# A change to a kernel

A Trainium2 kernel in raw Bass. Each change is traced through the code before it is run; then its result is given, and at the end why.

## The inputs

From the reference program:

~~~python
kernel_name = 'mk_macaron_d1_jaxref_r8_71a774'
~~~

The reference program's inputs, by name, type and shape:

~~~text
L0_attn_x: float32 [2, 2048, 256]
L0_attn_conv_w: float32 [3, 256, 192]
L0_attn_conv_b: float32 [192]
L0_attn_wq: float32 [64, 8, 64]
L0_attn_bq: float32 [8, 64]
L0_attn_wk: float32 [64, 8, 64]
L0_attn_bk: float32 [8, 64]
L0_attn_wv: float32 [64, 8, 64]
L0_attn_bv: float32 [8, 64]
L0_attn_wo: float32 [8, 64, 64]
L0_attn_bo: float32 [64]
L0_attn_proj_w: float32 [64, 256]
L0_attn_proj_b: float32 [256]
L0_ffn_gate_up_proj: float32 [8, 352, 256]
L0_ffn_down_proj: float32 [8, 256, 176]
L0_ffn_router_w: float32 [8, 256]
~~~

## The kernel

This version passes the check below. Parts that the changes do not touch are left out, as marked.

~~~python
from contextlib import ExitStack
import numpy as np
import concourse.bass as bass
from concourse import mybir
ALU = mybir.AluOpType
ACT = mybir.ActivationFunctionType
AX = mybir.AxisListType
F32 = mybir.dt.float32
F32R = mybir.dt.float32r
BF16 = mybir.dt.bfloat16
I32 = mybir.dt.int32
P = 128
BATCH, SEQ, D = 2, 2048, 256
TOKENS = BATCH * SEQ
TILES = TOKENS // P
DC = D // P
E, TOPK = 8, 2
H = 176
GU = 2 * H
HW = H // 2
HC = ((0, HW), (HW, HW))
EW = DC * GU + 2 * D
SLOT_TILES = (TOPK * TOKENS + E * (P - 1)) // P
SLOT_TILES += SLOT_TILES % 2
# ... lines 25 to 30 stand in the diff
GROUPS = TILES // GROUP
BATCHED = 4
EPS = 1e-5
# ... lines 34 to 39 stand in the diff
    def did(self, instruction):
        instruction.then_inc(self.sem, 1)
        self.n += 1
    def wait(self):
        self.eng.wait_ge(self.sem, self.loop + self.n)
    def enter(self, var, per_round):
        self.n0, self.per_round = self.n, per_round
        self.loop = var * per_round
# ... lines 48 to 53 stand in the diff
    with ctx:
        def sb(name, shape, dt=F32):
            return ctx.enter_context(nc.sbuf_tensor(name, shape, dt))
        def pb(name, banks):
            return ctx.enter_context(nc.psum_tensor(name, [P, 512 * banks], F32))
        def sem(name):
            return ctx.enter_context(nc.semaphore(name))
        x_sb = sb("x_sb", [P, TILES * D])
        h_ring = sb("h_ring", [P, GROUP, D])
# ... lines 63 to 75 stand in the diff
        ident_bf = sb("ident_bf", [P, P], BF16)
        before_bf = sb("before_bf", [P, P], BF16)
# ... lines 78 to 84 left out
        zeros = sb("zeros", [P, TILES * E])
        keep = sb("keep", [P, TILES])
        stats = sb("stats", [P, GROUP, 6])
        mv = sb("mv", [P, GROUP, 2])
# ... lines 89 to 106 stand in the diff
        eadj = sb("eadj", [P, E])
        slot = sb("slot", [P, TOPK, TILES])
# ... lines 109 to 152 stand in the diff
        F = pb("F", 1)
        SS = pb("SS", 2)
        G = pb("G", 1)
        loaded = sem("loaded")
        made = sem("made")
# ... lines 158 to 165 stand in the diff
        last = {n: sem(f"last_{n}") for n in "g0 g1 g2 g3 combined gate".split()}
        x_in = [sem(f"x_in{g}") for g in range(GROUPS)]
        R = [dict() for _ in range(2)]
        for L in range(2):
            for n in ("logits", "picked", "diff", "expd", "counted", "tiles", "lanes", "numbered", "tabled", "table", "gate_pool",
                      "staged", "g0", "g1", "g2", "g3", "rowsT", "rowsT_hi", "rowsT_lo", "gu", "silu",
                      "hid", "hidT", "hidT_hi", "hidT_lo",
# ... lines 173 to 181 stand in the diff
        passed_dve = sem("passed_dve")
        passed_pe = sem("passed_pe")
        ENGINES = 5
        block = ctx.enter_context(nc.Block())
        x_rows = x.rearrange("b s d -> (b s) d").rearrange("(i p) d -> p i d", p=P)
        out_rows = out.rearrange("b s d -> (b s) d").rearrange("(i p) d -> p i d", p=P)
        x_view = x_sb[:, :].rearrange("p (i d) -> p i d", d=D)
        w_view = w_lo[:, :].rearrange("p (e n) -> p e n", n=EW)
# ... lines 190 to 204 stand in the diff
            if not isinstance(n, int) or n > 0:
                eng.wait_ge(sem, n)
        FIRST_TURN, LOOP_FROM, LOOP_TO, LAST_TURN = -PRE - 1, 4, TILES - PRE - 1, TILES + POST
        def turns(eng, turn, chain=None, per=0):
            for i in range(FIRST_TURN, LOOP_FROM):
                turn(i, i % 2)
            with eng.Fori(0, (LOOP_TO - LOOP_FROM) // 2) as j:
                if chain:
                    chain.enter(j, per)
                for u in range(2):
                    turn(LOOP_FROM + 2 * j + u, u)
            if chain:
                chain.leave((LOOP_TO - LOOP_FROM) // 2)
            for i in range(LOOP_TO, LAST_TURN):
                turn(i, i % 2)
# ... lines 220 to 228 left out
        def is_tile(s):
# ... lines 230 to 235 stand in the diff
        @block.sync
        def _(sp):
# ... lines 238 to 258 left out
            def store_y(L):
# ... lines 260 to 262 left out
                with sp.Fori(0, SLOT_TILES // RING) as j:
                    for u in range(RING):
                        sp.wait_ge(r["y_sb"], RING * j + u + 1 + 2)
                        sp.dma_start(y_dram[bass.ds((RING * j + u) * P, P), :], y_sb[:, u, :]
                                     ).then_inc(r[f"st{u}"], 16)
                for u in range(RING):
# ... lines 269 to 274 stand in the diff
            store_second()
# ... lines 276 to 285 left out
        def _(pool):
            made_n = [0]
            def const_step(ins):
                ins.then_inc(made, 1)
                made_n[0] += 1
                pool.wait_ge(made, made_n[0])
# ... lines 292 to 305 left out
            const_step(pool.memset(keep[:, :], 1.0))
# ... lines 307 to 319 stand in the diff
                    for p in range(2):
                        pool.wait_ge(r["tiles"], 2 * j + p + 1)
                        for k in range(TOPK):
                            ins = pool.tensor_tensor(
# ... lines 324 to 351 left out
                        pool.sem_inc(z["gate"], 1)
# ... lines 353 to 357 left out
            def attention():
                t = T
                def turn(i, u):
# ... lines 361 to 366 left out
                    if there(b):
# ... lines 368 to 370 left out
                        pool.wait_ge(t["stage"], b + 1)
                        pool.sem_inc(t["gate"], 1)
                        for k in range(TOPK):
                            pool.indirect_dma_start(
# ... lines 375 to 381 stand in the diff
            end_phase(pool, 1)
# ... lines 383 to 392 left out
        def _(a):
            def experts(r):
                a.sem_inc(r["rowsT_hi"], 2)
                a.sem_inc(r["hidT_hi"], 2)
                a.sem_inc(r["y_sb"], 2)
# ... lines 398 to 426 left out
            def attention():
                t = T
                def turn(i, u):
# ... lines 430 to 452 stand in the diff
                        after(a, t["logits"], b)
                        a.activation(hT_sb[:, 0, :], A[:, D:2 * D], ACT.Copy).then_inc(t["hrT_sb"], 1)
                    if there(i + 1):
# ... lines 456 to 458 left out
                        for h in range(NH):
                            e = a.activation(pr[:, q, h, :], SS[:, h * P:(h + 1) * P], ACT.Exp,
# ... lines 461 to 467 stand in the diff
                a.preload_act_table(ACT.Copy)
                with a.Fori(0, TILES // 2) as j:
                    for p in range(2):
                        a.wait_ge(first["transposed"], 2 * j + p + 1)
# ... lines 472 to 474 left out
                a.activation(wtmp[:, 0, :], wtmp[:, 1, :], ACT.Exp).then_inc(r["expd"], 1)
# ... lines 476 to 482 stand in the diff
            experts(R[0])
# ... lines 484 to 491 left out
        def _(v):
            st = Steps(v, dve)
# ... lines 494 to 497 left out
            v.wait_ge(const, 3)
            v.tensor_scalar(erank[:, :], iota_f[:, 0:E], -float(E), None, ALU.add).then_inc(const, 1)
            v.tensor_scalar(number[:, :], iota_f[:, 0:TILES], float(P), part_f[:, 0:1], ALU.mult, ALU.add
# ... lines 501 to 519 stand in the diff
                    for u in range(GROUP):
                        st.did(v.bn_stats(stats[:, u, :], x_tile(GROUP * g + u)))
                    st.wait()
                    v.sem_inc(passed_dve, 1)
                    for u in range(GROUP):
                        st.did(v.bn_aggr(mv[:, u, :], stats[:, u, :]))
# ... lines 526 to 532 stand in the diff
                        if g:
                            v.wait_ge(first["transposed"], GROUP * (g - 1) + u + 1)
                        v.tensor_scalar(h_ring[:, u, :], x_tile(GROUP * g + u), mv[:, u, 0:1],
                                        rstd[:, u:u + 1], ALU.subtract, ALU.mult).then_inc(first["normed"], 1)
            def add_experts(z, t, q, rows_in):
                v.wait_ge(z[f"g{q}"], rows_in)
                for k in range(TOPK):
                    st.did(v.scalar_tensor_tensor(out=x_tile(t), in0=yg[:, q, k, :], scalar=wts[:, k, bass.ds(t, 1)],
                                                  in1=x_tile(t), op0=ALU.mult, op1=ALU.add))
                    st.wait()
                v.sem_inc(z["combined"], 1)
            def last_sum():
                v.sem_inc(last["combined"], PAIRS)
# ... lines 546 to 551 left out
            def route(L, from_psum):
# ... lines 553 to 603 left out
                with v.Fori(0, TILES // BATCHED // 2) as j:
                    for p in range(2):
                        v.wait_ge(r["tabled"], 2 * j + p + 1)
                        at = bass.ds((2 * j + p) * BATCHED, BATCHED)
                        for where, onehot, width, done in ((stile, tile_oh, SLOT_TILES, "tiles"),
                                                           (slane, lane_oh, P, "lanes")):
                            for k in range(TOPK):
                                ins = v.tensor_tensor(
# ... lines 612 to 628 left out
                v.sem_inc(r["hid"], 2)
                v.sem_inc(r["rowsT_lo"], 2)
                v.sem_inc(r["hidT_lo"], 2)
# ... lines 632 to 653 left out
            def attention():
                t = T
                def stats_of(b, col):
                    st.did(v.bn_stats(stats[:, col, :], x_tile(b)))
                    st.wait()
                    v.sem_inc(passed_dve, 1)
                    st.did(v.bn_aggr(mv4[:, col, :], stats[:, col, :]))
                def turn(i, u):
                    if there(i):
                        v.wait_ge(t["exp"], i + 1)
# ... lines 664 to 696 stand in the diff
                        st.did(v.tensor_reduce(nmax[:, q, :], SS[:, :].rearrange("p (h s) -> p h s", s=P), AX.X,
# ... lines 698 to 728 stand in the diff
                        v.tensor_copy(lg[:, bass.ds(b, 1), :].rearrange("p a e -> p (a e)"), G[:, P:P + E]
# ... lines 730 to 739 stand in the diff
            route(0, True)
# ... lines 741 to 751 left out
        def _(pe):
            held_regs = [pe.alloc_register(f"weights_held{u}") for u in range(2)]
            next_regs = [pe.alloc_register(f"weights_next{u}") for u in range(RING)]
            def weights_vo():
# ... lines 756 to 762 stand in the diff
                    pe.wait_ge(z["normed"], t + 1)
# ... lines 764 to 768 left out
                def logits(p, t):
# ... lines 770 to 801 left out
            def experts(r):
# ... lines 803 to 865 left out
                with pe.Fori(0, ROUNDS) as j:
                    at = [held(reg) for reg in held_regs + next_regs]
# ... lines 868 to 873 left out
                at = [held(reg) for reg in held_regs + next_regs]
                for u in range(2, 2 + RING):
                    s = RING * ROUNDS + u
# ... lines 877 to 914 stand in the diff
                            x = pe.transpose(CC[:, h * P:(h + 1) * P], pr[:, u, h, :], ident[:, :])
                        x.then_inc(t["prT"], 1)
# ... lines 917 to 923 stand in the diff
                        x.then_inc(t["xT"], 1)
                    if there(i - POST):
                        b, q = i - POST, (u + POST) % 2
# ... lines 927 to 969 stand in the diff
            pe.wait_ge(const, 5)
            first_router()
# ... lines 972 to 978 stand in the diff
            weights_vo()
            pe.wait_ge(const, 6)
# ... lines 981 to 986 left out
def kernel(**inputs):
# ... lines 988 to 990 left out
    from concourse.bass_utils import run_bass_kernel_spmd as _run
# ... lines 992 to 998 stand in the diff
        "wvT": _np.concatenate([a["L0_attn_wv"].transpose(2, 1, 0), a["L0_attn_bv"].T.reshape(KD, NH, 1)], 2),
# ... lines 1000 to 1021 left out
~~~

## The check

Each version is built for the chip and then run in the instruction-level simulator with its race detector on. The run must end, and the outputs must be finite and agree with the reference within bounds. A version can fail by a data race, a semaphore race, a deadlock, NaN or inf, wrong values, a read of memory that it has not written, or a refusal by the build. The simulator fills memory that was never written with NaN and refuses most reads of bytes that still belong to an earlier tile.

## Change 1, to the kernel above

~~~diff
--- before.py
+++ after.py
@@ -25,6 +25,9 @@
 TAPS, W = 3, 64
 NH, KD = 8, 64
 SCALE = float(KD) ** -0.5
+CW = TAPS * 3 * W + W
+V_AT = TAPS * 2 * W
+V_END = TAPS * 3 * W
 HEAD_AT = [4 * (h % 2) + h // 2 for h in range(NH)]
 PRE, POST = 5, 3
 GROUP = 8
@@ -34,6 +37,12 @@
 MAGIC = 12582912.0
 RSQRT_SEED = float(0x5F3759DF)
 MASKED = -1e9
+class Overlay:
+    def __init__(self, tensor):
+        self.tensor, self.at = tensor, 0
+    def take(self, rows, n, width):
+        first, self.at = self.at, self.at + n * width
+        return self.tensor[0:rows, first:self.at].rearrange("p (n w) -> p n w", w=width)
 class Steps:
     def __init__(self, eng, sem):
         self.eng, self.sem, self.n, self.loop = eng, sem, 0, 0
@@ -48,6 +57,19 @@
     def leave(self, rounds):
         assert self.n == self.n0 + self.per_round, (self.n - self.n0, self.per_round)
         self.n, self.loop = self.n0 + rounds * self.per_round, 0
+NEWTON = 1 + 3 * 4
+def newton(eng, st, va, g, t):
+    st.did(eng.tensor_scalar(g.bitcast(I32), va.bitcast(I32), -0.5, RSQRT_SEED, ALU.mult, ALU.add))
+    st.wait()
+    for _ in range(3):
+        st.did(eng.tensor_tensor(t, g, g, ALU.mult))
+        st.wait()
+        st.did(eng.tensor_tensor(t, t, va, ALU.mult))
+        st.wait()
+        st.did(eng.tensor_scalar(t, t, -0.5, 1.5, ALU.mult, ALU.add))
+        st.wait()
+        st.did(eng.tensor_tensor(g, g, t, ALU.mult))
+        st.wait()
 def macaron_kernel(nc, x, conv_w, conv_b, wq, wk, wvT, wo, bq, bk, bo, proj_w, proj_b, gupT, dpT, rwT,
                    out, h_dram, y_dram):
     ctx = ExitStack()
@@ -63,13 +85,15 @@
         w_lo = sb("w_lo", [P, E * EW])
         w_hi = sb("w_hi", [P, E * EW], F32R)
         rw_sb = sb("rw_sb", [P, DC * E])
-        conv_sb = sb("conv_sb", [P, TAPS * DC, 3 * W])
+        conv_lo = sb("conv_lo", [P, DC, CW], F32R)
+        conv_hi = sb("conv_hi", [P, DC, CW], F32R)
         convb_sb = sb("convb_sb", [P, 2])
-        wq_sb = sb("wq_sb", [W + 1, NH * KD])
-        wk_sb = sb("wk_sb", [W + 1, NH * KD])
+        wqk_lo = sb("wqk_lo", [W + 1, 2, NH * KD], F32R)
+        wqk_hi = sb("wqk_hi", [W + 1, 2, NH * KD], F32R)
         wvT_sb = sb("wvT_sb", [KD, NH, W + 1])
         wo_sb = sb("wo_sb", [KD, NH, W])
-        vo_sb = sb("vo_sb", [W + 1, NH * W])
+        wvo_hi = sb("wvo_hi", [W + 1, NH * W], F32R)
+        wvo_lo = sb("wvo_lo", [W + 1, NH * W], F32R)
         bo_sb = sb("bo_sb", [W, 1])
         proj_sb = sb("proj_sb", [W + 1, D])
         ident = sb("ident", [P, P])
@@ -89,18 +113,21 @@
         var = sb("var", [P, GROUP])
         rstd = sb("rstd", [P, GROUP])
         nt = sb("nt", [P, GROUP])
+        shared = sb("shared", [P, 2752])
+        shared_r = sb("shared_r", [P, 2048], F32R)
         hT_sb = sb("hT_sb", [P, 2, D])
         lg = sb("lg", [P, TILES, E])
-        lg2 = sb("lg2", [P, TILES, E])
-        tmp = sb("tmp", [P, TILES, E])
+        in_routing = Overlay(shared)
+        lg2 = in_routing.take(P, TILES, E)
+        tmp = in_routing.take(P, TILES, E)
         top = sb("top", [P, TOPK, TILES])
         pick = sb("pick", [P, TOPK, TILES])
         oh = sb("oh", [P, TOPK, TILES, E])
         sel_bf = sb("sel_bf", [P, TILES * E], BF16)
         wts = sb("wts", [P, TOPK, TILES])
         wtmp = sb("wtmp", [P, 2, TILES])
-        tot = sb("tot", [P, E, TILES])
-        cum = sb("cum", [P, E, TILES])
+        tot = in_routing.take(P, E, TILES)
+        cum = in_routing.take(P, E, TILES)
         ecnt = sb("ecnt", [P, E])
         etil = sb("etil", [P, E])
         etcum = sb("etcum", [P, E])
@@ -109,44 +136,54 @@
         stile = sb("stile", [P, TOPK, TILES])
         slane = sb("slane", [P, TOPK, TILES])
         slot_i = sb("slot_i", [P, TOPK, TILES], I32)
-        eidw = sb("eidw", [1, SLOT_TILES, E])
+        eidw = in_routing.take(1, SLOT_TILES, E)
         eidf = sb("eidf", [1, SLOT_TILES])
         at_i = sb("at_i", [1, SLOT_TILES + 2], I32)
         pr = sb("pr", [P, 2, NH, P])
         number = sb("number", [P, TILES])
         lane_oh = pr[:, :, :, :].rearrange("p b (k n) s -> p b k n s", k=TOPK)
-        tile_oh = h_ring[:, :, :].rearrange("p i d -> p (i d)")[:, 0:2 * TOPK * BATCHED * SLOT_TILES].rearrange(
-            "p (b k n s) -> p b k n s", b=2, k=TOPK, n=BATCHED)
+        tile_oh = in_routing.take(P, 2 * TOPK * BATCHED, SLOT_TILES).rearrange("p (b k n) s -> p b k n s", b=2, k=TOPK)
         tok_i = sb("tok_i", [P, SLOT_TILES], I32)
         RING = 4
         PAIRS = 4
         stage = sb("stage", [P, 2, RING], I32)
-        rows = sb("rows", [P, RING, D])
-        rowsT_hi = sb("rowsT_hi", [P, 2, D], F32R)
-        rowsT_lo = sb("rowsT_lo", [P, 2, D], F32R)
-        gate = sb("gate", [P, 2, H])
-        hid = sb("hid", [P, 2, H])
-        hidT_hi = sb("hidT_hi", [HW, 2, 2 * P], F32R)
-        hidT_lo = sb("hidT_lo", [HW, 2, 2 * P], F32R)
-        y_sb = sb("y_sb", [P, RING, D])
+        in_experts, in_experts_r = Overlay(shared), Overlay(shared_r)
+        rows = in_experts.take(P, RING, D)
+        rowsT_hi = in_experts_r.take(P, 2, D)
+        rowsT_lo = in_experts_r.take(P, 2, D)
+        gate = in_experts.take(P, 2, H)
+        hid = in_experts.take(P, 2, H)
+        hidT_hi = in_experts_r.take(HW, 2, 2 * P)
+        hidT_lo = in_experts_r.take(HW, 2, 2 * P)
+        y_sb = in_experts.take(P, RING, D)
         cstage = sb("cstage", [P, PAIRS, TOPK], I32)
         yg = sb("yg", [P, PAIRS, TOPK, D])
-        xT = sb("xT", [P, 2, DC, P + TAPS - 1])
-        qT = sb("qT", [W + 1, P])
-        kT = sb("kT", [W + 1, P])
-        vT = sb("vT", [W + 1, P])
-        qh = sb("qh", [P, 512])
-        kh = sb("kh", [P, 512])
-        vo = sb("vo", [P, 2, 512])
+        in_attention, in_attention_r = Overlay(shared), Overlay(shared_r)
+        qh_hi = in_attention_r.take(P, 1, 512)[:, 0, :]
+        qh_lo = in_attention_r.take(P, 1, 512)[:, 0, :]
+        kh_hi = in_attention_r.take(P, 1, 512)[:, 0, :]
+        kh_lo = in_attention_r.take(P, 1, 512)[:, 0, :]
+        vo = in_attention.take(P, 2, 512)
+        prT = in_attention.take(P, NH, P)
+        ha = in_attention.take(P, 2, D)
+        xT_hi = sb("xT_hi", [P, 2, DC, P + TAPS - 1], F32R)
+        xT_lo = sb("xT_lo", [P, 2, DC, P + TAPS - 1], F32R)
+        vtap = sb("vtap", [W, P])
+        qkv = sb("qkv", [W, 3, P])
+        qkv_hi = sb("qkv_hi", [W + 1, 3, P], F32R)
+        qkv_lo = sb("qkv_lo", [W + 1, 3, P], F32R)
         nmax = sb("nmax", [P, 2, NH])
         psums = sb("psums", [P, 2, NH])
         prec = sb("prec", [P, 2, NH])
-        prT = sb("prT", [P, NH, P])
-        mha = sb("mha", [P, W])
         mhaT = sb("mhaT", [W + 1, P])
-        ha = sb("ha", [P, 2, D])
         hr = sb("hr", [P, 2, D])
         mv4 = sb("mv4", [P, 4, 2])
+        var4 = sb("var4", [P, 4])
+        nt4 = sb("nt4", [P, 4])
+        rstd4 = sb("rstd4", [P, 4])
+        shift4 = sb("shift4", [P, 4])
+        conv_in = yg[:, :, :, :].rearrange("p n k d -> p (n k d)")[:, 0:DC * V_END].rearrange("p (c n) -> p c n", c=DC)
+        wqk_in = h_ring[0:W + 1, :, :].rearrange("p i d -> p (i d)")[:, 0:2 * NH * KD].rearrange("p (a n) -> p a n", a=2)
         A = pb("A", 1)
         B = pb("B", 1)
         CC = pb("CC", 2)
@@ -158,8 +195,9 @@
         const = sem("const")
         phase = sem("phase")
         dve = sem("dve")
-        act = sem("act")
+        pool_steps = sem("pool_steps")
         wprep = sem("wprep")
+        late = sem("late")
         high = sem("high")
         low = sem("low")
         first = {n: sem(f"first_{n}") for n in "normed transposed copied stored".split()}
@@ -173,9 +211,10 @@
                       "y", "y_sb", "st0", "st1", "st2", "st3"):
                 R[L][n] = sem(f"r{L}_{n}")
         T = {n: sem(f"a_{n}") for n in (
-            "g0", "g1", "gate", "stage", "combined", "normed", "xT", "hrT", "xT_sb", "hrT_sb", "halo", "qk", "v",
-            "qkv_sb", "qh", "kh", "vh", "qh_sb", "kh_sb", "vo_sb", "scores", "max", "exp", "rec", "norm", "prT",
-            "prT_a", "prT_d", "mha", "mha_sb", "mhaT", "mhaT_sb", "out", "logits", "res", "lg", "routed", "stored0", "stored1")}
+            "g0", "g1", "gate", "stage", "combined", "moments", "rstd", "normed", "xT", "hrT", "xT_hi", "xT_lo",
+            "hrT_sb", "halo", "conv", "qkv", "qkv_hi", "qkv_lo", "qh", "kh", "vh", "qh_hi", "kh_hi", "heads", "vo",
+            "scores", "max", "exp", "rec", "norm", "prT", "prT_even", "prT_odd", "mha", "mhaT", "out", "logits", "res",
+            "lg", "routed", "stored0", "stored1")}
         written = sem("written")
         rw_in = sem("rw_in")
         final = sem("final")
@@ -190,15 +229,20 @@
         loads = [(w_view[:, :, 0:DC * GU], gupT)]
         loads += [(w_view[0:HW, :, DC * GU + c * D:DC * GU + (c + 1) * D], dpT[o:o + w, :, :])
                   for c, (o, w) in enumerate(HC)]
-        loads += [(conv_sb[:, :, :], conv_w), (convb_sb[:, 0:1], conv_b[0:2 * W, :]),
-                  (convb_sb[0:W, 1:2], conv_b[2 * W:3 * W, :]), (wq_sb[0:W, :], wq), (wq_sb[W:W + 1, :], bq),
-                  (wk_sb[0:W, :], wk), (wk_sb[W:W + 1, :], bk), (wvT_sb[:, :, :], wvT),
+        loads += [(conv_in, conv_w), (convb_sb[:, 0:1], conv_b[0:2 * W, :]),
+                  (convb_sb[W:2 * W, 1:2], conv_b[2 * W:3 * W, :]), (wvT_sb[:, :, :], wvT),
                   (wo_sb[:, :, :], wo), (bo_sb[:, :], bo), (proj_sb[0:W, :], proj_w), (proj_sb[W:W + 1, :], proj_b)]
-        N_CONST = 10 + BATCH + 4
+        late_loads = [(wqk_in[0:W, 0, :], wq), (wqk_in[W:W + 1, 0, :], bq), (wqk_in[0:W, 1, :], wk),
+                      (wqk_in[W:W + 1, 1, :], bk)]
+        N_CONST = 10 + BATCH + 4 + 1 + 2 * DC
         def weight_parts():
             for e in range(E):
                 for rows_of, cols in ((P, slice(e * EW, e * EW + DC * GU)), (HW, slice(e * EW + DC * GU, (e + 1) * EW))):
-                    yield w_lo[0:rows_of, cols], w_hi[0:rows_of, cols]
+                    yield w_lo[0:rows_of, cols], w_hi[0:rows_of, cols], w_lo[0:rows_of, cols].bitcast(F32R)
+            for c in range(DC):
+                yield conv_in[:, c, :], conv_hi[:, c, 0:V_END], conv_lo[:, c, 0:V_END]
+            for n in range(2):
+                yield wqk_in[:, n, :], wqk_hi[:, n, :], wqk_lo[:, n, :]
         def x_tile(t):
             return x_sb[:, bass.ds(t * D, D)]
         def after(eng, sem, n):
@@ -230,6 +274,8 @@
             return not isinstance(s, int) or 0 <= s < SLOT_TILES
         def there(b):
             return not isinstance(b, int) or 0 <= b < TILES
+        def upto(n):
+            return min(n, TILES) if isinstance(n, int) else n
         def end_phase(eng, k):
             eng.drain().then_inc(phase, 1)
             eng.wait_ge(phase, ENGINES * (k + 1))
@@ -269,6 +315,8 @@
                     sp.wait_ge(r[f"st{u}"], 16 * (SLOT_TILES // RING + 1))
             store_first()
             end_phase(sp, 0)
+            for dst, src in late_loads:
+                sp.dma_start(dst, src).then_inc(late, 16)
             end_phase(sp, 1)
             store_y(0)
             end_phase(sp, 2)
@@ -307,13 +355,19 @@
             for b in range(1, BATCH + 1):
                 edge = b * TILES // BATCH - 1
                 const_step(pool.memset(keep[:, edge:edge + 1], 0.0))
-            for t in (qT, kT, vT, mhaT):
-                const_step(pool.memset(t[W:W + 1, :], 1.0))
+            const_step(pool.memset(mhaT[W:W + 1, :], 1.0))
+            const_step(pool.memset(qkv[:, :, :], 1.0))
+            const_step(pool.tensor_copy(qkv_hi[W:W + 1, :, :], qkv[0:1, :, :]))
+            const_step(pool.memset(qkv[:, :, :], 0.0))
+            const_step(pool.tensor_copy(qkv_lo[W:W + 1, :, :], qkv[0:1, :, :]))
+            for c in range(DC):
+                for part in (conv_hi, conv_lo):
+                    const_step(pool.tensor_copy(part[:, c, V_END:], zeros[:, 0:W]))
             assert made_n[0] == N_CONST
             def low_parts():
-                for n, (whole, hi) in enumerate(weight_parts()):
+                for n, (whole, hi, lo) in enumerate(weight_parts()):
                     pool.wait_ge(high, n + 1)
-                    pool.tensor_tensor(whole.bitcast(F32R), whole, hi.bitcast(F32), ALU.subtract).then_inc(low, 1)
+                    pool.tensor_tensor(lo, whole, hi.bitcast(F32), ALU.subtract).then_inc(low, 1)
             def numbers(L):
                 r = R[L]
                 with pool.Fori(0, TILES // BATCHED // 2) as j:
@@ -375,7 +429,20 @@
                                 out=yg[:, q, k, :], out_offset=None, in_=y_dram[:, :],
                                 in_offset=bass.IndirectOffsetOnAxis(ap=cstage[:, q, k:k + 1], axis=0)
                             ).then_inc(t[f"g{q}"], 16)
-                turns(pool, turn)
+                    if u == 1:
+                        pool.wait_ge(t["moments"], i - FIRST_TURN + 1)
+                        after(pool, t["normed"], upto(i + 4))
+                        after(pool, t["routed"], upto(i - 2))
+                        steps.did(pool.tensor_scalar(var4[:, :], mv4[:, :, 1], EPS, None, ALU.add))
+                        steps.wait()
+                        newton(pool, steps, var4[:, :], rstd4[:, :], nt4[:, :])
+                        steps.did(pool.tensor_tensor(shift4[:, :], mv4[:, :, 0], rstd4[:, :], ALU.mult))
+                        steps.wait()
+                        steps.did(pool.tensor_scalar(shift4[:, :], shift4[:, :], -1.0, None, ALU.mult))
+                        steps.wait()
+                        pool.sem_inc(t["rstd"], 2)
+                steps = Steps(pool, pool_steps)
+                turns(pool, turn, steps, 3 + NEWTON)
             end_phase(pool, 0)
             low_parts()
             numbers(0)
@@ -430,23 +497,45 @@
                     if there(i + 1):
                         b, q = i + 1, (u + 1) % 2
                         a.wait_ge(t["qh"], b + 1)
-                        a.activation(qh[:, :], CC[:, 0:512], ACT.Copy, scale=SCALE).then_inc(t["qh_sb"], 1)
+                        a.activation(qh_hi, CC[:, 0:512], ACT.Copy, scale=SCALE).then_inc(t["qh_hi"], 1)
+                        a.wait_ge(t["kh"], b + 1)
+                        a.activation(kh_hi, CC[:, 512:1024], ACT.Copy).then_inc(t["kh_hi"], 1)
                         a.wait_ge(t["vh"], b + 1)
-                        a.activation(vo[:, q, :], F[:, :], ACT.Copy).then_inc(t["vo_sb"], 1)
+                        a.activation(vo[:, q, :], F[:, :], ACT.Copy).then_inc(t["vo"], 1)
+                    if u == 0 and (there(i + 4) or there(i - POST) or there(i - POST + 1)):
+                        a.wait_ge(t["rstd"], i - FIRST_TURN)
+                        for b, dst, done, col in ((i + 3, ha, t["normed"], 0), (i - POST, hr, t["routed"], 2)):
+                            for k in range(2):
+                                if not there(b + k):
+                                    continue
+                                if col == 0:
+                                    after(a, t["xT"], b + k - 1)
+                                    place = 1 - k
+                                else:
+                                    after(a, t["hrT"], b + k - 1)
+                                    after(a, t[f"stored{k}"], 8 * (b - 1 if k == 0 else b + 1))
+                                    place = k
+                                a.activation(dst[:, place, :], x_tile(b + k), ACT.Identity,
+                                             bias=shift4[:, col + k:col + k + 1],
+                                             scale=rstd4[:, col + k:col + k + 1]).then_inc(done, 1)
+                    if there(i + 2):
+                        a.wait_ge(t["qkv"], i + 3)
+                        a.activation(qkv_hi[0:W, :, :], qkv[:, :, :], ACT.Copy).then_inc(t["qkv_hi"], 1)
                     if there(i):
                         a.wait_ge(t["prT"], i + 1)
-                        a.activation(prT[:, 0:4, :], CC[:, 0:512].rearrange("p (h n) -> p h n", h=4),
-                                     ACT.Copy).then_inc(t["prT_a"], 1)
+                        for half, done in enumerate(("prT_even", "prT_odd")):
+                            a.activation(prT[:, 4 * half:4 * half + 4, :],
+                                         CC[:, 512 * half:512 * (half + 1)].rearrange("p (h n) -> p h n", h=4),
+                                         ACT.Copy).then_inc(t[done], 1)
                     if there(i + 3):
                         b, q = i + 3, (u + 3) % 2
                         a.wait_ge(t["xT"], b + 1)
                         if there(i - POST):
                             a.wait_ge(t["hrT"], i - POST + 1)
-                        after(a, t["qk"], b - 1)
-                        after(a, t["v"], b - 1)
+                        after(a, t["conv"], b - 1)
                         after(a, t["halo"], b - 1)
-                        a.activation(xT[:, q, :, TAPS - 1:], A[:, 0:D].rearrange("p (c n) -> p c n", c=DC),
-                                     ACT.Copy).then_inc(t["xT_sb"], 1)
+                        a.activation(xT_hi[:, q, :, TAPS - 1:], A[:, 0:D].rearrange("p (c n) -> p c n", c=DC),
+                                     ACT.Copy).then_inc(t["xT_hi"], 1)
                     if there(i - POST):
                         b = i - POST
                         a.wait_ge(t["hrT"], b + 1)
@@ -461,7 +550,7 @@
                                              bias=nmax[:, q, h:h + 1], accum_out=psums[:, q, h:h + 1])
                         e.then_inc(t["exp"], 1)
                 a.wait_ge(wprep, 1)
-                a.activation(vo_sb[:, :], A[0:W + 1, :], ACT.Copy).then_inc(wprep, 1)
+                a.activation(wvo_hi[:, :], A[0:W + 1, :], ACT.Copy).then_inc(wprep, 1)
                 a.preload_act_table(ACT.Exp)
                 turns(a, turn)
             def first_copies():
@@ -476,7 +565,9 @@
             a.sem_inc(first["copied"], 2)
             first_copies()
             end_phase(a, 0)
-            for whole, hi in weight_parts():
+            for n, (whole, hi, _) in enumerate(weight_parts()):
+                if n == 2 * E + DC:
+                    a.wait_ge(late, 16 * len(late_loads))
                 a.activation(hi, whole, ACT.Copy).then_inc(high, 1)
             difference(R[0])
             end_phase(a, 1)
@@ -501,19 +592,6 @@
                             ).then_inc(const, 1)
             v.wait_ge(const, 5)
             v.memset(at_i[:, :], 0)
-            def newton(cols):
-                va, g, t = var[:, 0:cols], rstd[:, 0:cols], nt[:, 0:cols]
-                st.did(v.tensor_scalar(t.bitcast(I32), va.bitcast(I32), 1, None, ALU.logical_shift_right))
-                st.wait()
-                st.did(v.tensor_scalar(g.bitcast(I32), t.bitcast(I32), -1.0, RSQRT_SEED, ALU.mult, ALU.add))
-                st.wait()
-                for _ in range(3):
-                    st.did(v.tensor_tensor(t, g, g, ALU.mult))
-                    st.wait()
-                    st.did(v.scalar_tensor_tensor(out=t, in0=t, scalar=-0.5, in1=va, op0=ALU.mult, op1=ALU.mult))
-                    st.wait()
-                    st.did(v.scalar_tensor_tensor(out=g, in0=t, scalar=1.5, in1=g, op0=ALU.add, op1=ALU.mult))
-                    st.wait()
             def first_norm():
                 for g in range(GROUPS):
                     v.wait_ge(x_in[g], 16)
@@ -526,7 +604,7 @@
                     st.wait()
                     st.did(v.tensor_scalar(var[:, :], mv[:, :, 1], EPS, None, ALU.add))
                     st.wait()
-                    newton(GROUP)
+                    newton(v, st, var[:, :], rstd[:, :], nt[:, :])
                     if g:
                         v.wait_ge(first["stored"], 16 * g)
                     for u in range(GROUP):
@@ -664,33 +742,36 @@
                         v.reciprocal(prec[:, u, :], psums[:, u, :]).then_inc(t["rec"], 1)
                     if there(i + 2):
                         b, q = i + 2, u
-                        v.wait_ge(t["xT_sb"], b + 1)
-                        after(v, t["qk"], b)
-                        after(v, t["v"], b)
-                        v.tensor_scalar(xT[:, 1 - q, :, 0:TAPS - 1], xT[:, q, :, P:P + TAPS - 1],
-                                        keep[:, bass.ds(b, 1)], None, ALU.mult).then_inc(t["halo"], 1)
+                        v.wait_ge(t["xT_lo"], b + 1)
+                        after(v, t["conv"], b)
+                        for part in (xT_hi, xT_lo):
+                            halo = v.tensor_scalar(part[:, 1 - q, :, 0:TAPS - 1], part[:, q, :, P:P + TAPS - 1].bitcast(F32),
+                                                   keep[:, bass.ds(b, 1)], None, ALU.mult)
+                        halo.then_inc(t["halo"], 1)
                     if there(i + 1):
-                        v.wait_ge(t["kh"], i + 2)
-                        v.tensor_copy(kh[:, :], CC[:, 512:1024]).then_inc(t["kh_sb"], 1)
-                    if u == 0 and (there(i + 4) or there(i - POST) or there(i - POST + 1)):
+                        v.wait_ge(t["qh_hi"], i + 2)
+                        v.scalar_tensor_tensor(out=qh_lo, in0=CC[:, 0:512], scalar=SCALE, in1=qh_hi.bitcast(F32),
+                                               op0=ALU.mult, op1=ALU.subtract)
+                        v.wait_ge(t["kh_hi"], i + 2)
+                        v.tensor_tensor(kh_lo, CC[:, 512:1024], kh_hi.bitcast(F32), ALU.subtract
+                                        ).then_inc(t["heads"], 1)
+                    if there(i + PRE):
+                        b, q = i + PRE, (u + PRE) % 2
+                        add_experts(t, b, q, 8 * TOPK * (b - q + 2))
+                        if u == 0:
+                            after(v, t["rstd"], i - FIRST_TURN)
+                        stats_of(b, u)
+                    if there(i + 2):
+                        v.wait_ge(t["conv"], i + 3)
+                        after(v, t["qkv_hi"], i + 2)
+                        v.tensor_scalar(qkv[:, 0, :], B[0:W, 0:P], convb_sb[0:W, 0:1], None, ALU.add)
+                        v.tensor_scalar(qkv[:, 1, :], B[W:2 * W, 0:P], convb_sb[W:2 * W, 0:1], None, ALU.add)
+                        st.did(v.tensor_scalar(vtap[:, :], B[W:2 * W, P + 1:2 * P + 1], convb_sb[W:2 * W, 1:2], None,
+                                               ALU.add))
                         st.wait()
-                        st.did(v.tensor_scalar(var[:, 0:4], mv4[:, :, 1], EPS, None, ALU.add))
+                        st.did(v.tensor_tensor(qkv[:, 2, :], B[0:W, P:2 * P], vtap[:, :], ALU.add))
                         st.wait()
-                        newton(4)
-                        for b, dst, done, col in ((i + 3, ha, t["normed"], 0), (i - POST, hr, t["routed"], 2)):
-                            for k in range(2):
-                                if not there(b + k):
-                                    continue
-                                if col == 0:
-                                    after(v, t["xT"], b + k - 1)
-                                    place = 1 - k
-                                else:
-                                    after(v, t["hrT"], b + k - 1)
-                                    after(v, t[f"stored{k}"], 8 * (b - 1 if k == 0 else b + 1))
-                                    place = k
-                                v.tensor_scalar(dst[:, place, :], x_tile(b + k), mv4[:, col + k, 0:1],
-                                                rstd[:, col + k:col + k + 1], ALU.subtract, ALU.mult
-                                                ).then_inc(done, 1)
+                        v.sem_inc(t["qkv"], 1)
                     if there(i + 1):
                         q = (u + 1) % 2
                         v.wait_ge(t["scores"], i + 2)
@@ -698,31 +779,29 @@
                                                ALU.max))
                         st.wait()
                         v.tensor_scalar(nmax[:, q, :], nmax[:, q, :], -1.0, None, ALU.mult).then_inc(t["max"], 1)
-                    if there(i):
-                        v.wait_ge(t["prT"], i + 1)
-                        v.tensor_copy(prT[:, 4:8, :], CC[:, 512:1024].rearrange("p (h n) -> p h n", h=4)
-                                      ).then_inc(t["prT_d"], 1)
-                    if there(i - 1):
-                        v.wait_ge(t["mhaT"], i)
-                        v.tensor_scalar(mhaT[0:W, :], G[0:W, 0:P], bo_sb[:, 0:1], None, ALU.add
-                                        ).then_inc(t["mhaT_sb"], 1)
-                    if there(i + PRE):
-                        b, q = i + PRE, (u + PRE) % 2
-                        add_experts(t, b, q, 8 * TOPK * (b - q + 2))
-                        stats_of(b, u)
                     if there(i + 2):
-                        v.wait_ge(t["v"], i + 3)
-                        v.tensor_scalar(qT[0:W, :], B[0:W, 0:P], convb_sb[0:W, 0:1], None, ALU.add)
-                        v.tensor_scalar(kT[0:W, :], B[W:2 * W, 0:P], convb_sb[W:2 * W, 0:1], None, ALU.add)
-                        v.tensor_scalar(vT[0:W, :], B[0:W, P:2 * P], convb_sb[0:W, 1:2], None, ALU.add
-                                        ).then_inc(t["qkv_sb"], 1)
+                        v.wait_ge(t["qkv_hi"], i + 3)
+                        v.tensor_tensor(qkv_lo[0:W, :, :], qkv[:, :, :], qkv_hi[0:W, :, :].bitcast(F32), ALU.subtract
+                                        ).then_inc(t["qkv_lo"], 1)
+                    if there(i + 3):
+                        b, q = i + 3, (u + 3) % 2
+                        v.wait_ge(t["xT_hi"], b + 1)
+                        v.tensor_tensor(xT_lo[:, q, :, TAPS - 1:], A[:, 0:D].rearrange("p (c n) -> p c n", c=DC),
+                                        xT_hi[:, q, :, TAPS - 1:].bitcast(F32), ALU.subtract).then_inc(t["xT_lo"], 1)
                     if there(i - 1):
                         b = i - 1
                         v.wait_ge(t["out"], b + 1)
+                        if there(i - POST):
+                            v.wait_ge(t["logits"], i - POST + 1)
                         st.did(v.tensor_tensor(x_tile(b), x_tile(b), G[:, D:2 * D], ALU.add))
                         st.wait()
                         v.sem_inc(t["res"], 1)
+                        if u == 0:
+                            after(v, t["rstd"], i - FIRST_TURN)
                         stats_of(b, 2 + u)
+                    if u == 1:
+                        st.wait()
+                        v.sem_inc(t["moments"], 2)
                     if there(i - POST):
                         b = i - POST
                         v.wait_ge(t["logits"], b + 1)
@@ -730,10 +809,17 @@
                                       ).then_inc(t["lg"], 1)
                     if there(i):
                         v.wait_ge(t["mha"], i + 1)
-                        v.tensor_copy(mha[:, :], F[:, 0:W]).then_inc(t["mha_sb"], 1)
+                        v.tensor_scalar(mhaT[0:W, :], F[0:W, 0:P], bo_sb[:, 0:1], None, ALU.add
+                                        ).then_inc(t["mhaT"], 1)
+                v.wait_ge(wprep, 2)
+                v.tensor_tensor(wvo_lo[:, :], A[0:W + 1, :], wvo_hi[:, :].bitcast(F32), ALU.subtract).then_inc(wprep, 1)
                 st.did(v.memset(mv4[:, :, :], 1.0))
-                v.memset(xT[:, 0, :, 0:TAPS - 1], 0.0).then_inc(const, 1)
-                turns(v, turn, st, 12 + 2 * (1 + TOPK + 2 + 3))
+                for part in (xT_hi, xT_lo):
+                    lead = v.tensor_scalar(part[:, 0, :, 0:TAPS - 1],
+                                           zeros[:, 0:DC * (TAPS - 1)].rearrange("p (c n) -> p c n", c=DC),
+                                           1.0, None, ALU.mult)
+                lead.then_inc(const, 1)
+                turns(v, turn, st, 2 * (TOPK + 2 + 2 + 1 + 3))
             first_norm()
             end_phase(v, 0)
             v.wait_ge(loaded, 16 * len(loads))
@@ -756,7 +842,7 @@
                 for h in range(NH):
                     i = pe.matmul(A[0:W + 1, h * W:(h + 1) * W], wvT_sb[:, h, :], wo_sb[:, h, :], start=True, stop=True)
                 i.then_inc(wprep, 1)
-                pe.wait_ge(wprep, 2)
+                pe.wait_ge(wprep, 3)
             def first_router():
                 z = first
                 def turn(u, t):
@@ -877,38 +963,59 @@
                     step(s, s, 0, at[u], at[u - 2])
             def attention():
                 t = T
+                def split(dst, stationary, moving, start, stop, **kw):
+                    for n, (s, m) in enumerate(((0, 0), (0, 1), (1, 0))):
+                        x = pe.matmul(dst, stationary[s], moving[m], start=start and n == 0, stop=stop and n == 2, **kw)
+                    return x
                 def turn(i, u):
                     if there(i + 1):
                         b, q = i + 1, (u + 1) % 2
-                        pe.wait_ge(t["qkv_sb"], b + 1)
-                        after(pe, t["prT_a"], i)
-                        after(pe, t["prT_d"], i)
-                        for o, wgt, src, done in ((0, wq_sb, qT, "qh"), (512, wk_sb, kT, "kh")):
+                        pe.wait_ge(t["qkv_lo"], b + 1)
+                        after(pe, t["prT_odd"], i)
+                        for n, done in enumerate(("qh", "kh")):
                             for m in range(4):
-                                x = pe.matmul(CC[:, o + m * P:o + (m + 1) * P], wgt[:, m * P:(m + 1) * P], src[:, :],
-                                              start=True, stop=True)
+                                cols = slice(m * P, (m + 1) * P)
+                                x = split(CC[:, 512 * n + m * P:512 * n + (m + 1) * P],
+                                          (wqk_hi[:, n, cols], wqk_lo[:, n, cols]),
+                                          (qkv_hi[:, n, :], qkv_lo[:, n, :]), True, True)
                             x.then_inc(t[done], 1)
-                        after(pe, t["mha_sb"], i)
-                        after(pe, t["vo_sb"], b)
-                        pe.matmul(F[:, :], vT[:, :], vo_sb[:, :], start=True, stop=True).then_inc(t["vh"], 1)
-                        pe.wait_ge(t["qh_sb"], b + 1)
-                        pe.wait_ge(t["kh_sb"], b + 1)
+                        after(pe, t["mhaT"], i)
+                        after(pe, t["vo"], b)
+                        split(F[:, :], (qkv_hi[:, 2, :], qkv_lo[:, 2, :]), (wvo_hi[:, :], wvo_lo[:, :]), True, True
+                              ).then_inc(t["vh"], 1)
+                    if there(i + 2):
+                        b, q = i + 2, u
+                        pe.wait_ge(t["xT_lo"], b + 1)
+                        after(pe, t["halo"], b)
+                        after(pe, t["qkv"], b)
+                        for c in range(DC):
+                            for k in range(TAPS):
+                                split(B[:, 0:P], (conv_hi[:, c, k * P:(k + 1) * P],
+                                                  conv_lo[:, c, k * P:(k + 1) * P]),
+                                      (xT_hi[:, q, c, k:k + P], xT_lo[:, q, c, k:k + P]),
+                                      c == 0 and k == 0, c == DC - 1 and k == TAPS - 1)
+                        for c in range(DC):
+                            split(B[:, P:2 * P + TAPS - 1], (conv_hi[:, c, V_AT:V_AT + P],
+                                                             conv_lo[:, c, V_AT:V_AT + P]),
+                                  (xT_hi[:, q, c, :], xT_lo[:, q, c, :]), c == 0, False, skip_group_check=True)
+                        for c in range(DC):
+                            x = split(B[:, P:2 * P], (conv_hi[:, c, V_AT + P:], conv_lo[:, c, V_AT + P:]),
+                                      (xT_hi[:, q, c, TAPS - 1:], xT_lo[:, q, c, TAPS - 1:]), False, c == DC - 1,
+                                      skip_group_check=True)
+                        x.then_inc(t["conv"], 1)
+                    if there(i + 1):
+                        b = i + 1
+                        pe.wait_ge(t["heads"], b + 1)
                         after(pe, t["exp"], b)
                         for m in range(2):
                             pe.matmul(SS[:, 512 * m:512 * (m + 1)], ident_bf[:, :], mask_bf[:, :], start=True,
                                       stop=False, skip_group_check=True)
                         for h in range(NH):
                             lo, at, m = KD * (h % 2), HEAD_AT[h], h // 2
-                            x = pe.matmul(SS[:, at * P:(at + 1) * P], qh[lo:lo + KD, m * P:(m + 1) * P],
-                                          kh[lo:lo + KD, m * P:(m + 1) * P], start=False, stop=(m == 3),
-                                          skip_group_check=True)
+                            part = (slice(lo, lo + KD), slice(m * P, (m + 1) * P))
+                            x = split(SS[:, at * P:(at + 1) * P], (qh_hi[part], qh_lo[part]), (kh_hi[part], kh_lo[part]),
+                                      False, m == 3, skip_group_check=True)
                         x.then_inc(t["scores"], 1)
-                    if there(i - 1):
-                        pe.wait_ge(t["mha_sb"], i)
-                        after(pe, t["res"], i - 1)
-                        after(pe, t["lg"], i - POST)
-                        pe.sem_inc(passed_pe, 1)
-                        pe.transpose(G[0:W, 0:P], mha[:, :], ident[:, :]).then_inc(t["mhaT"], 1)
                     if there(i):
                         pe.wait_ge(t["norm"], i + 1)
                         for h in range(NH):
@@ -917,7 +1024,7 @@
                     if there(i + 3):
                         b, q = i + 3, (u + 1) % 2
                         pe.wait_ge(t["normed"], b + 1)
-                        after(pe, t["xT_sb"], b)
+                        after(pe, t["xT_lo"], b)
                         after(pe, t["hrT_sb"], i - POST)
                         for c in range(DC):
                             x = pe.transpose(A[:, c * P:(c + 1) * P], ha[:, q, c * P:(c + 1) * P], ident[:, :])
@@ -927,43 +1034,29 @@
                         pe.wait_ge(t["routed"], b + 1)
                         after(pe, t["hrT_sb"], b)
                         if not there(i + 3):
-                            pe.wait_ge(t["xT_sb"], TILES)
+                            pe.wait_ge(t["xT_lo"], TILES)
                         for c in range(DC):
                             x = pe.transpose(A[:, D + c * P:D + (c + 1) * P], hr[:, u, c * P:(c + 1) * P],
                                              ident[:, :])
                         x.then_inc(t["hrT"], 1)
-                    if there(i + 2):
-                        b, q = i + 2, u
-                        pe.wait_ge(t["xT_sb"], b + 1)
-                        after(pe, t["halo"], b)
-                        after(pe, t["qkv_sb"], b)
-                        for o, w, dst, done in ((0, 2 * W, B[:, 0:P], "qk"), (2 * W, W, B[0:W, P:2 * P], "v")):
-                            for c in range(DC):
-                                for k in range(TAPS):
-                                    x = pe.matmul(dst, conv_sb[:, k * DC + c, o:o + w], xT[:, q, c, k:k + P],
-                                                  start=(c == 0 and k == 0), stop=(c == DC - 1 and k == TAPS - 1))
-                            x.then_inc(t[done], 1)
+                    after(pe, t["res"], upto(i - 1))
+                    after(pe, t["lg"], i - POST)
                     if there(i - 1):
-                        pe.wait_ge(t["mhaT_sb"], i)
+                        pe.wait_ge(t["mhaT"], i)
+                        pe.matmul(G[:, D:2 * D], mhaT[:, :], proj_sb[:, :], start=True, stop=True
+                                  ).then_inc(t["out"], 1)
                     if there(i - POST):
-                        if not there(i - 1):
-                            pe.wait_ge(t["res"], TILES)
                         pe.wait_ge(t["hrT_sb"], i - POST + 1)
-                        after(pe, t["lg"], i - POST)
                         for c in range(DC):
                             x = pe.matmul(G[:, P:P + E], hT_sb[:, 0, c * P:(c + 1) * P], rw_sb[:, c * E:(c + 1) * E],
                                           start=(c == 0), stop=(c == DC - 1))
                         x.then_inc(t["logits"], 1)
-                    if there(i - 1):
-                        pe.matmul(G[:, D:2 * D], mhaT[:, :], proj_sb[:, :], start=True, stop=True
-                                  ).then_inc(t["out"], 1)
                     if there(i):
-                        pe.wait_ge(t["prT_a"], i + 1)
-                        pe.wait_ge(t["prT_d"], i + 1)
-                        pe.wait_ge(t["vo_sb"], i + 2 if there(i + 1) else i + 1)
-                        for h in range(NH):
-                            x = pe.matmul(F[:, 0:W], prT[:, HEAD_AT[h], :], vo[:, u, h * W:(h + 1) * W],
-                                          start=(h == 0), stop=(h == NH - 1))
+                        pe.wait_ge(t["vo"], i + 2 if there(i + 1) else i + 1)
+                        for n, h in enumerate(list(range(0, NH, 2)) + list(range(1, NH, 2))):
+                            pe.wait_ge(t["prT_even" if n < 4 else "prT_odd"], i + 1)
+                            x = pe.matmul(F[0:W, 0:P], vo[:, u, h * W:(h + 1) * W], prT[:, HEAD_AT[h], :],
+                                          start=(n == 0), stop=(n == NH - 1))
                         x.then_inc(t["mha"], 1)
                 turns(pe, turn)
             pe.wait_ge(rw_in, 16)
@@ -972,7 +1065,7 @@
             pe.wait_ge(loaded, 16 * len(loads))
             end_phase(pe, 0)
             route(0)
-            pe.wait_ge(low, 2 * E)
+            pe.wait_ge(low, 2 * E + DC + 2)
             end_phase(pe, 1)
             experts(R[0])
             end_phase(pe, 2)
@@ -992,7 +1085,8 @@
     a = {n: _np.asarray(v) for n, v in inputs.items()}
     f32 = {
         "x": a["L0_attn_x"],
-        "conv_w": a["L0_attn_conv_w"].reshape(TAPS, DC, P, 3 * W).transpose(2, 0, 1, 3).reshape(P, TAPS * DC, 3 * W),
+        "conv_w": _np.concatenate([part.reshape(TAPS, DC, P, -1).transpose(2, 1, 0, 3).reshape(P, DC, -1) for part in
+                                   (a["L0_attn_conv_w"][:, :, 0:2 * W], a["L0_attn_conv_w"][:, :, 2 * W:])], 2),
         "conv_b": a["L0_attn_conv_b"].reshape(3 * W, 1),
         "wq": a["L0_attn_wq"].reshape(W, NH * KD),
         "wk": a["L0_attn_wk"].reshape(W, NH * KD),
~~~

### Trace

1. Hunks in order.
 - Constants: CW=640, V_AT=384, V_END=576. `Overlay`; `newton` moved out, with `NEWTON`=13.
 - Buffers: conv, wqk and wvo become hi/lo F32R pairs; `shared` and `shared_r` overlay routing, experts and attention.
 - Semaphores: `act` leaves; `pool_steps`, `late`, `moments`, `rstd` and others arrive.
 - Loads: conv through `yg`, wq/wk through `h_ring` late.
 - Pool: ones, zeros, low parts, rstd of attention. ACT: normalisation, hi parts, all prT copies. DVE: lo parts, new order. PE: `split`, new v convolution, mha already transposed, new G order. Host: conv layout.

2. Overlay sizes. SLOT_TILES = 9208//128 = 71, made 72. Routing takes 4*256 + 576 + 16*72 = 2752. Experts take 1024+352+352+1024 = 2752, and in F32R 4*512 = 2048. Attention takes 1024+1024+512 = 2560, and 4*512 = 2048. All fit. Uses are separated by `end_phase` (drain, then all five engines).

3. SBUF space. Printed tensors: x 32768, h_ring 8192, w 77824, conv 10240, wqk 8192, wvT/wo/wvo 8224, proj and identities about 2050, norm tiles 1500, shared pair 19200, hT/lg/oh and routing about 8500, pr 8192, yg 8192, xT 4160, qkv family 5120, hr/mhaT 2560, rest about 1000. That is near 206000 bytes before the omitted lines, against about 212992 usable. A complete sum cannot be formed; no overflow shows.

4. Constants. Old count 10+2+4 held four memsets. The new block has mhaT, two memsets and two copies, which is 5, plus 2*DC = 4 copies. `N_CONST` adds 1+4, which agrees. `qkv_hi` row 64 is ones and `qkv_lo` row 64 is zeros; `const_step` waits between each pair.

5. Weights. `weight_parts` yields 16+2+2 = 20. ACT waits `late` at n == 18, the first wqk part, and 4 loads give 64. Pool follows through `high`, PE waits `low` 20. `h_ring` is loaded after phase 0, when `tile_oh` no longer lives there; the completion wait in `store_first` is left out. `conv_in` uses 1152 of 2048 columns of `yg`, and gathers into `yg` begin phases later.

6. Convolution of v. Columns 384:512 are taps 0 and 1, columns 512:640 are tap 2 and the zeros. Rows 0:64 at P+n get tap0·x[n] + tap2·x[n+2]; rows 64:128 at P+n+1 hold tap1·x[n+1], plus zeros. `vtap` reads B[64:128, 129:257], inside the 130 columns written, with the bias at partitions 64:128. The host transpose (P, DC, TAPS, width) gives this order. The second `start` clears the bank's bits only after the qk group is complete, and the data stay.

7. Step counts. Pool per round: 1+13+2 = 16 = `3 + NEWTON`. DVE per turn: 2+2 (experts, stats), 2 (vtap, sum), 1 (max), 1+2 (res, stats) = 10, twice, as passed to `turns`. Turns run -6..3, the loop 4..25 in 11 rounds, then 26..34.

8. `moments`/`rstd`. At i=-5 DVE makes moments 2 and Pool waits for 2, then rstd is 2; ACT at i=-4 waits rstd 2 and normalises tile 0 from column 1, stats made at i=-5. Middle, i=11: Pool waits moments 18 and `normed` 15 (ACT turn 10 did tiles 13 and 14), `routed` 9 (tiles 7 and 8). At i=33 it waits moments 40, normed 32, routed 31; ACT turn 32 did tiles 29 and 30. All are reachable. Can DVE overwrite mv4 while Pool reads? At u == 0 it waits rstd i+6, exactly the count after Pool turn i-1; the u == 1 writes follow.

9. Newton: g ≈ seed − bits/2, then t=g², t·va, −0.5t+1.5, g·t. This is correct, and shift = −mean·rstd matches Identity with scale and bias. mv4 was preset to 1.0, so column 0 at i=-5 is finite.

10. Deadlock, turn i. PE: qh/kh/vh, conv i+2, scores, prT, A transposes, G, mha. ACT: qh_hi, kh_hi, vo, norm, qkv_hi, prT, xT_hi, hrT_sb, exp. DVE: rec, halo, lo heads, experts, qkv, max, qkv_lo, xT_lo, res, moments, lg, mhaT. `qkv_hi` needs DVE's qkv, which needs conv and ACT's earlier kh_hi. DVE's xT_lo needs xT_hi, which needs hrT from PE, which needs `routed` from ACT earlier. res needs `out`, which needs mhaT of the turn before. PE's `res` i-1 and `lg` i-3 come from DVE's preceding turn. No cycle forms. The body of Pool's `norm` is not printed.

11. Buffer reuse. qkv_hi tile i+2 is overwritten after `qkv`, hence after conv i+2, which PE issues behind its qh/kh/vh of tile i+1; matmuls complete in order. The DVE read of qkv_hi lies one turn earlier. xT slots are guarded by `conv` and `halo`. F is guarded by `mhaT` and `vo`. CC is guarded by `prT_odd` before writing and `heads` before transposing. ACT reads CC bank 1 while DVE reads bank 0, then DVE waits `kh_hi`.

12. G bank. Removed waits: mha_sb, mhaT_sb, prT_d. DVE now waits `out` and `logits` before reading G for `res`, so PE is not writing the bank; `lg` follows logits. PE waits `res` and `lg` before either write. At i=33 `upto(32)` still demands the last res.

13. A bank. DVE reads A[:, 0:D] for `xT_lo` after `xT_hi`. ACT goes on to `a.activation(hT_sb[:, 0, :], A[:, D:2 * D]` with waits on hrT and logits only. Is anything ordering these two reads? Nothing does: both lie in the one 2 KiB bank A. The Trainium skill's PSUM page says ScalarE and VectorE reads of one bank and quadrant at once do collide on hardware. The data do not conflict, both are reads. The check names a bank conflict among data races, and whether it counts two reads is not shown. PE is kept out of the bank: ACT waits hrT before xT_hi, and PE waits xT_lo and hrT_sb before writing.

14. mha orientation: stationary vo[keys, 64], moving prT[keys, queries], out F[0:64, 0:128], bo per partition. Even heads sit at positions 0..3, matching `prT_even`. wvo: wprep 1, 2, 3 in order PE, ACT, DVE, and PE waits for 3.

15. `passed_pe` loses one increment in attention and `act` disappears; any remaining user would be in omitted lines. The printed lines show none.

16. Weighing: counts, overlays, values and waits agree on every traced trip. The riskiest access is the pair of unordered reads of bank A, which no line orders; it matters only if the race detector counts read against read. For writes, `after(pe, t["xT_lo"], b)` and the hrT_sb wait close the bank. The forecast is a pass, with a data race as the main alternative.

Verdict before the run: it passes the check (chance of passing: 67 in 100).

### Result

The version failed with a data race.

~~~text
PsumBankConflict: PSUM bank conflict (core 0): DVE READ(A) and the earlier Activation READ(A) both use PSUM bank 0, partitions 0-31, and nothing orders them: the earlier instruction is Activation instruction #419 and engine DVE is only synchronized with Activation instructions through #418.
Prior Instruction I-1585 : ACT Activation wait:S[a_hrT]>=1 out=[dt.float32@hT_sb_set:[[512, 128], [1, 256]]] in=[dt.float32@A_set+256:[[512, 128], [1, 256]], 0, 1, 0] func=ActivationFunctionType.Copy  update:S[a_hrT_sb]++1
Current Instruction I-2821 : DVE TensorTensor wait:S[a_xT_hi]>=7 out=[dt.float32r@xT_lo_set+2:[[520, 128], [130, 2], [1, 128]]] in=[dt.float32@A_set:[[512, 128], [1, 256]], dt.float32@xT_hi_set+2:[[520, 128], [130, 2], [1, 128]]] op=AluOpType.subtract  update:S[a_xT_lo]++1
~~~

## Trying a fix

Step 13 found this. Activation #419 is the `hT_sb` copy from `A`; DVE's wait `S[a_xT_hi]>=7` (tile 6, turn 3) covers only #418. The `xT_lo` subtract therefore needs `hrT_sb` for tile `i - POST`; no other printed bank shows the same gap.

~~~diff
--- before.py
+++ after.py
@@ -787,4 +787,6 @@
                         b, q = i + 3, (u + 3) % 2
                         v.wait_ge(t["xT_hi"], b + 1)
+                        if there(i - POST):
+                            v.wait_ge(t["hrT_sb"], i - POST + 1)
                         v.tensor_tensor(xT_lo[:, q, :, TAPS - 1:], A[:, 0:D].rearrange("p (c n) -> p c n", c=DC),
                                         xT_hi[:, q, :, TAPS - 1:].bitcast(F32), ALU.subtract).then_inc(t["xT_lo"], 1)
~~~

DVE now reads `A` only after ACT's second read of the same turn. The next ACT reads follow PE transposes that already wait for `xT_lo`. No cycle arises: `hrT_sb` needs `hrT`, which ACT awaited before `xT_hi`, and `logits` of the turn before. No step count changes. The main remaining risk is a later fault, in the loop, the tail or the overlay's return to routing, that this stop hid; it keeps the chance well below certainty. Chance of passing: 77 in 100.

The patched version passed the check.

The run confirms that waiting for `hrT_sb` removes the reported conflict and that no fault hidden behind it stops the check; the patched version was not run on a chip. The wait cures the fault by real ordering in the turns 3 to 28, where both reads exist. It gives up the overlap of the `xT_lo` subtract with ACT's `hT_sb` copy; the change otherwise stays whole.

## Why change 1 failed

The Trainium skill's PSUM page gives the rule: two engines in one bank and quadrant must be ordered, reads against reads and disjoint columns included. It reports an error notification and mostly wrong data for colliding reads, so a chip is exposed whenever the two overlap in time. Before the change ACT alone read `A` in these turns, on one in-order queue.

The trace in hindsight. Step 13 asked the right question and answered "Nothing does". It then softened the answer with "The data do not conflict, both are reads" and "whether it counts two reads is not shown". Its sentence "The check names a bank conflict among data races" has no support in the printed check, which names a data race and no bank conflict. The PSUM page cited in that step states that read against read collides, at disjoint columns too. The hazard on the chip was therefore settled before the run, and a forecast of failure was the sounder reading.

Step 16 is the deciding false step. Its clause "it matters only if the race detector counts read against read" is false, since the reads can collide on a chip whatever the detector counts. It repeats that "no line orders" the reads and still forecasts a pass, ranking a certain lack of order below agreement of counts.

Steps 2, 5 and 7 hold on recount: 72 slot tiles, 2752 and 2048 columns, `low` 20, 16 Pool steps per round, 10 DVE steps per turn.

To carry over. When a change adds a read of a PSUM bank on a second engine, list every access to that bank and quadrant by the other engines, and check that each is ordered before or after the new read. Two unordered reads by ScalarE and VectorE in one bank and quadrant are a conflict even at disjoint columns.
